# A change to a kernel

A Trainium2 kernel in Tile for eight cores. Each change is traced through the code before it is run; then its result is given, and at the end why.

## The inputs

From the reference program:

~~~python
kernel_name = 'mk_seq_postln_d1_jaxref_r4_a9acad'
~~~

The reference program's inputs, by name, type and shape, before any split over the cores:

~~~text
L0_attn_x: bfloat16 [4, 1024, 256]
L0_attn_W_qkv: bfloat16 [768, 256]
L0_attn_W_out: bfloat16 [256, 256]
L0_ffn_shared_w1: bfloat16 [1024, 256]
L0_ffn_shared_b1: bfloat16 [1024]
L0_ffn_shared_w2: bfloat16 [256, 1024]
L0_ffn_shared_b2: bfloat16 [256]
L0_ffn_router_w: bfloat16 [8, 256]
L0_ffn_router_b: bfloat16 [8]
L0_ffn_spec_w1: bfloat16 [8, 1024, 256]
L0_ffn_spec_b1: bfloat16 [8, 1024]
L0_ffn_spec_w2: bfloat16 [8, 256, 1024]
L0_ffn_spec_b2: bfloat16 [8, 256]
~~~

## The kernel

This version passes the check below.

~~~python
import numpy as np
import ml_dtypes
import concourse.tile as tile
import concourse.bass as bass
from concourse import mybir
BF = mybir.dt.bfloat16
F16 = mybir.dt.float16
F32 = mybir.dt.float32
I32 = mybir.dt.int32
U32 = mybir.dt.uint32
AF = mybir.ActivationFunctionType
ALU = mybir.AluOpType
AX = mybir.AxisListType
ET = mybir.EngineType
PSUM = bass.MemoryType.PSUM
NT = 4
NE = 8
LN_EPS = 1e-5
def input_shard_spec():
    return {"L0_attn_x": (("core_a", "core_b"), None, None)}
def _tables():
    p = np.arange(128)
    ident = np.eye(128)
    tri = (p[:, None] < p[None, :]).astype(np.float64)
    head = (p[:, None] // 16 == p[None, :] // 16).astype(np.float64)
    head8 = (p[:, None] // 16 == np.arange(8)[None, :]).astype(np.float64)
    ex = np.zeros((128, 2, 128))
    for j in range(2):
        for h in range(8):
            ex[8 * j + h, j, 16 * h:16 * h + 16] = -1.0
    cb = np.concatenate([ident, tri, head, head8, ex.reshape(128, 256)], 1)
    cb = cb.astype(ml_dtypes.bfloat16)
    io8 = np.tile(np.arange(8)[None], (128, 8))
    tm = np.tile(np.repeat(128.0 * (np.arange(8) % 4), 8)[None], (128, 1))
    cf = np.concatenate([io8, tm, p[:, None], np.ones((128, 8)), np.full((128, 1), -0.5),
                         np.full((128, 4), np.e)], 1).astype(np.float32)
    mb = np.zeros((2, 128, 1), np.float32)
    mb[0] = -3e38
    return cb, cf, mb
def kernel(tc, ins, outs):
    nc = tc.nc
    x = ins["L0_attn_x"][0]
    wqkv = ins["L0_attn_W_qkv"]
    wout = ins["L0_attn_W_out"]
    sw1, sb1 = ins["L0_ffn_shared_w1"], ins["L0_ffn_shared_b1"]
    sw2, sb2 = ins["L0_ffn_shared_w2"], ins["L0_ffn_shared_b2"]
    rw, rb = ins["L0_ffn_router_w"], ins["L0_ffn_router_b"]
    ew1, eb1 = ins["L0_ffn_spec_w1"], ins["L0_ffn_spec_b1"]
    ew2, eb2 = ins["L0_ffn_spec_w2"], ins["L0_ffn_spec_b2"]
    out = outs[0].rearrange("b (h t p) d -> (b h) t p d", h=2, p=128)
    tcb, tcf, tmb = _tables()
    dcb, dcf, dmb = (nc.inline_tensor(a, name=n) for a, n in ((tcb, "tcb"), (tcf, "tcf"), (tmb, "tmb")))
    from contextlib import ExitStack
    with ExitStack() as st:
        cst = st.enter_context(tc.tile_pool(name="cst", bufs=1))
        wrk = st.enter_context(tc.tile_pool(name="wrk", bufs=4))
        pmm = st.enter_context(tc.tile_pool(name="pmm", bufs=3, space=PSUM))
        pxg = st.enter_context(tc.tile_pool(name="pxg", bufs=1, space=PSUM))
        pyp = st.enter_context(tc.tile_pool(name="pyp", bufs=2, space=PSUM))
        pac = st.enter_context(tc.tile_pool(name="pac", bufs=1, space=PSUM))
        def mm(shape, dt=F32):
            return pmm.tile(shape, dt, tag="mm", name="mm")
        def yp(shape, dt=F32):
            return pyp.tile(shape, dt, tag="yp", name="yp")
        wqkvT = cst.tile([128, 2, 768], BF, name="wqkvT")
        xT = cst.tile([128, 2, 1024], BF, name="xT")
        woT = cst.tile([128, 2, 272], BF, name="woT")
        mb = cst.tile([128, 1], F32, name="mb")
        cb = cst.tile([128, tcb.shape[1]], BF, name="cb")
        cf = cst.tile([128, tcf.shape[1]], F32, name="cf")
        won = cst.tile([128, 2, 256], BF, name="won")
        rwn = cst.tile([8, 256], BF, name="rwn")
        b1n = cst.tile([72, 128], BF, name="b1n")
        b2n = cst.tile([9, 256], BF, name="b2n")
        rbb = cst.tile([128, 8], BF, name="rbb")
        nc.sync.dma_start_transpose(out=xT[:], in_=x[:, :])
        nc.sync.dma_start_transpose(out=wqkvT[:], in_=wqkv[:, :])
        nc.sync.dma_start_transpose(out=woT[:, :, 0:256], in_=wout[:, :])
        nc.scalar.dma_start(out=cb[:], in_=dcb[:, :])
        nc.scalar.dma_start(out=rwn[:], in_=rw[:, :])
        nc.scalar.dma_start(out=won[:], in_=wout[:, :].rearrange("(k p) f -> p k f", p=128))
        nc.scalar.dma_start(out=cf[:], in_=dcf[:, :])
        nc.scalar.dma_start(out=rbb[:], in_=rb[:].partition_broadcast(128))
        nc.scalar.dma_start(out=b1n[0:64], in_=eb1[:, :].rearrange("e (c p) -> (e c) p", p=128))
        nc.scalar.dma_start(out=b1n[64:72], in_=sb1[:].rearrange("(c p) -> c p", p=128))
        nc.scalar.dma_start(out=b2n[0:8], in_=eb2[:, :])
        nc.scalar.dma_start(out=b2n[8:9], in_=sb2[:].rearrange("(o f) -> o f", o=1))
        hp_ = nc.gpsimd.partition_id() % 2
        nc.gpsimd.dma_start(out=mb[:], in_=dmb[bass.ds(hp_, 1)].rearrange("o p f -> (o p) f"))
        hf = nc.tensor.partition_id() % 2
        own = [bass.ds(hf * 512 + t * 128, 128) for t in range(NT)]
        ownall = bass.ds(hf * 512, 512)
        w1 = [cst.tile([128, 2, 1024], BF, name=f"w1_{e}") for e in range(NE + 1)]
        w2 = [cst.tile([128, 8, 256], BF, name=f"w2_{e}") for e in range(NE + 1)]
        nc.sync.dma_start_transpose(out=w1[NE][:], in_=sw1[:, :])
        nc.sync.dma_start_transpose(out=w2[NE][:], in_=sw2[:, :])
        for e in range(NE):
            nc.sync.dma_start_transpose(out=w1[e][:], in_=ew1[e])
            nc.sync.dma_start_transpose(out=w2[e][:], in_=ew2[e])
        ident = cb[:, 0:128]
        tri = cb[:, 128:256]
        bd = cb[:, 256:392]
        hd8 = cb[:, 384:392]
        ex = cb[:, 392:648].rearrange("p (j c) -> p j c", j=2)
        io8 = cf[:, 0:64].rearrange("p (a b) -> p a b", b=8)
        tmul = cf[:, 64:128].rearrange("p (a b) -> p a b", b=8)
        pcol = cf[:, 128:129]
        one8 = cf[:, 129:137]
        mhalf = cf[:, 137:138]
        econ = cf[:, 138:142]
        va = cst.tile([128, 8, 2, 136], BF, name="va")
        ones = cst.tile([128, 128], BF, name="ones")
        iot = cst.tile([128, 513], F16, name="iot")
        yst = [cst.tile([128, 2, 512], BF, name=f"yst{i}") for i in range(2)]
        comb = cst.tile([128, NT, 9], BF, name="comb")
        snap = cst.tile([128, NT, 2, 144], BF, name="snap")
        nc.gpsimd.memset(va[:, :, :, 128:136], 1.0)
        nc.gpsimd.memset(ones[:], 1.0)
        nc.gpsimd.iota(iot[:], pattern=[[1, 513]], base=0, channel_multiplier=0, allow_small_or_imprecise_dtypes=True)
        nc.gpsimd.memset(comb[:], 1.0)
        for y_ in yst:
            nc.gpsimd.memset(y_[:], 0.0)
        for t in range(NT):
            nc.gpsimd.tensor_copy(snap[:, t, :, 136:144], hd8.unsqueeze(1).to_broadcast([128, 2, 8]))
        io0 = iot[:, 0:512]
        io1 = iot[:, 1:513]
        nc.scalar.preload_act_table(AF.Exp)
        def proj(alloc, cols, toks):
            ps = alloc([128, 2, 256])
            for i in range(2):
                for k in range(2):
                    nc.tensor.matmul(ps[:, i, :], lhsT=xT[:, k, toks[i]], rhs=wqkvT[:, k, cols], start=(k == 0), stop=(k == 1))
            return ps
        Q, K, V = slice(0, 256), slice(256, 512), slice(512, 768)
        pre = [slice(t * 128, (t + 1) * 128) for t in range(NT)]
        mx = cst.tile([128, NT, 16], BF, name="mx")
        for i in range(2):
            q = proj(mm, Q, own[2 * i:2 * i + 2])
            nc.vector.tensor_reduce(mx[:, 2 * i:2 * i + 2, :].rearrange("p t h -> p (t h)"),
                                    q[:].rearrange("p t (h d) -> p (t h) d", d=16), axis=AX.X, op=ALU.max)
        kk = cst.tile([128, 8, 256], BF, name="kk")
        def kv(i, toks, bias):
            kp = proj(mm, K, toks)
            ko = kk[:, 2 * i:2 * i + 2, :]
            if bias is None:
                nc.scalar.activation(ko, kp[:], AF.Exp)
            else:
                nc.scalar.activation(ko, kp[:], AF.Exp, bias=bias)
            vp = proj(yp, V, toks)
            for a in range(2):
                (nc.vector.tensor_copy if a == 0 else nc.scalar.copy)(
                    va[:, 2 * i + a, :, 0:128], vp[:, a, :].rearrange("p (j c) -> p j c", j=2))
        run2 = pxg.tile([128, 512], F32, tag="xg", name="run")
        run = run2[:, 0:272].rearrange("p (j c) -> p j c", j=2)
        def accum(t):
            for j in range(2):
                nc.tensor.matmul(run[:, j, :], lhsT=kk[:, t, j * 128:(j + 1) * 128], rhs=va[:, t, j, :],
                                 start=(t == 0 and j == 0), stop=False, skip_group_check=True)
        kv(0, pre[0:2], mb[:])
        kv(1, pre[2:4], mb[:])
        mxp = mm([16, 512], BF)
        for t in range(NT):
            nc.tensor.transpose(mxp[:, t * 128:(t + 1) * 128], mx[:, t, :], ident)
        mxT = cst.tile([16, 512], BF, name="mxT")
        nc.vector.tensor_copy(mxT[:], mxp[:])
        kv(2, own[0:2], None)
        qT = pac.tile([128, 2, 512], F32, tag="acc", name="qT")
        eT = cst.tile([128, 2, 512], BF, name="eT")
        for j in range(2):
            for k in range(2):
                nc.tensor.matmul(qT[:, j, :], lhsT=wqkvT[:, k, j * 128:(j + 1) * 128], rhs=xT[:, k, ownall], start=(k == 0), stop=False)
        for j in range(2):
            nc.tensor.matmul(qT[:, j, :], lhsT=ex[0:16, j, :], rhs=mxT[:], start=False, stop=True)
            nc.scalar.activation(eT[:, j, :], qT[:, j, :], AF.Exp)
        kv(3, own[2:4], None)
        for t in range(4):
            accum(t)
        hs = cst.tile([128, NT, 2, 136], BF, name="hs")
        bdb = bd.unsqueeze(1).to_broadcast([128, 2, 136])
        def snapshot(t):
            nc.vector.tensor_tensor(snap[:, t, :, 0:136], run, bdb, op=ALU.mult)
            hp = yp([128, 2, 136])
            for j in range(2):
                nc.tensor.matmul(hp[:, j, :], lhsT=kk[0:64, 4 + t, j * 128:(j + 1) * 128], rhs=va[0:64, 4 + t, j, :],
                                 start=(j == 0), stop=True, skip_group_check=True)
            nc.vector.tensor_tensor(hs[:, t], hp[:], bdb, op=ALU.mult)
            if t < NT - 1:
                accum(4 + t)
        rwT = cst.tile([128, 2, 8], BF, name="rwT")
        glo = cst.tile([128, 2, 8], BF, name="glo")
        srw = cst.tile([128, 8], F32, name="srw")
        rbf = cst.tile([128, 8], F32, name="rbf")
        b1T = cst.tile([128, 72], F32, name="b1T")
        def fold():
            rwp = mm([128, 2, 8], BF)
            for k in range(2):
                nc.tensor.transpose(rwp[:, k, :], rwn[:, k * 128:(k + 1) * 128], ident[0:8, 0:8])
            nc.vector.tensor_copy(rwT[:], rwp[:])
            gp = mm([128, 3, 8])
            for j in range(2):
                for k in range(2):
                    nc.tensor.matmul(gp[:, j, :], lhsT=won[:, k, j * 128:(j + 1) * 128], rhs=rwT[:, k, :],
                                     start=(j == 0 and k == 0), stop=(k == 1), skip_group_check=True)
            for k in range(2):
                nc.tensor.matmul(gp[:, 2, :], lhsT=ones[:], rhs=rwT[:, k, :], start=False, stop=(k == 1), skip_group_check=True)
            nc.vector.tensor_copy(woT[:, :, 256:264], gp[:, 0:2, :])
            nc.vector.tensor_tensor(glo[:], gp[:, 0:2, :], woT[:, :, 256:264], op=ALU.subtract)
            nc.vector.tensor_copy(srw[:], gp[:, 2, :])
            nc.gpsimd.tensor_copy(rbf[:], rbb[:])
            b1p = mm([128, 72], BF)
            nc.tensor.transpose(b1p[:], b1n[:], ident[0:72, 0:72])
            nc.vector.tensor_copy(b1T[:], b1p[:])
        aT = cst.tile([128, 2, 512], BF, name="aT")
        x1 = cst.tile([128, NT, 256], BF, name="x1")
        x1T = cst.tile([128, 2, 512], BF, name="x1T")
        lg = cst.tile([128, NT, 8], F32, name="lg")
        m8 = cst.tile([128, NT, 8], F32, name="m8")
        i8 = cst.tile([128, NT, 8], U32, name="i8")
        ats, zs, mvs, rss = {}, {}, {}, {}
        def stA(t):
            num = mm([128, 2, 144])
            for j in range(2):
                nc.tensor.matmul(num[:, j, :], lhsT=eT[:, j, pre[t]], rhs=snap[:, t, j, :], start=(j == 0), stop=False, skip_group_check=True)
            for j in range(2):
                nc.tensor.matmul(num[64:128, j, 0:136], lhsT=eT[:, j, t * 128 + 64:t * 128 + 128], rhs=hs[:, t, j, :], start=False, stop=True, skip_group_check=True)
            ds_ = wrk.tile([128, 2, 8], F32, name="ds")
            nc.vector.tensor_scalar(ds_[:], num[:, :, 136:144], scalar1=4e-6, scalar2=None, op0=ALU.mult)
            nc.vector.tensor_tensor(ds_[:], num[:, :, 128:136], ds_[:], op=ALU.max)
            rc = wrk.tile([128, 2, 8], F32, name="rc")
            nc.vector.reciprocal(rc[:], ds_[:])
            at = wrk.tile([128, 2, 8, 16], BF, name="at")
            nc.vector.tensor_tensor(at[:], num[:, :, 0:128].rearrange("p j (h e) -> p j h e", e=16),
                                    rc[:].unsqueeze(3).to_broadcast([128, 2, 8, 16]), op=ALU.mult)
            ats[t] = at
        def stB(t):
            if t % 2 == 0:
                zs[t // 2] = pac.tile([128, 2, 512], F32, tag="acc", name="zz")
            z = zs[t // 2][:, t % 2, 0:264]
            for k in range(2):
                nc.tensor.matmul(z[:, k * 128:(k + 1) * 128], lhsT=xT[:, k, own[t]], rhs=ident, start=(k == 0), stop=False, skip_group_check=True)
                nc.tensor.matmul(z[:, 256:264], lhsT=xT[:, k, own[t]], rhs=rwT[:, k, :], start=False, stop=False, skip_group_check=True)
            ap_ = yp([128, 2, 128], BF)
            for j in range(2):
                nc.tensor.transpose(ap_[:, j, :], ats[t][:, j].rearrange("p h e -> p (h e)"), ident)
            nc.scalar.copy(aT[:, :, pre[t]], ap_[:])
            for j in range(2):
                nc.tensor.matmul(z, lhsT=aT[:, j, pre[t]], rhs=woT[:, j, 0:264], start=False, stop=False, skip_group_check=True)
            for j in range(2):
                nc.tensor.matmul(z[:, 256:264], lhsT=aT[:, j, pre[t]], rhs=glo[:, j, :], start=False, stop=(j == 1), skip_group_check=True)
        def stats(ps):
            bs = wrk.tile([128, 6], F32, name="bs")
            nc.vector.bn_stats(bs[:], ps)
            mv = wrk.tile([128, 2], F32, name="mv")
            nc.vector.bn_aggr(mv[:], bs[:])
            ve = wrk.tile([128, 1], F32, name="ve")
            nc.gpsimd.tensor_scalar(ve[:], mv[:, 1:2], scalar1=LN_EPS, scalar2=1.0, op0=ALU.add, op1=ALU.mult)
            rs = wrk.tile([128, 1], F32, name="rs")
            nc.gpsimd.tensor_tensor(rs[:], ve[:], mhalf, op=ALU.pow)
            return mv, rs
        def stC(t):
            mvs[t], rss[t] = stats(zs[t // 2][:, t % 2, 0:256])
        def stD(t):
            z, mv, rs = zs[t // 2][:, t % 2, 0:264], mvs[t], rss[t]
            nc.vector.tensor_scalar(x1[:, t, :], z[:, 0:256], scalar1=mv[:, 0:1], scalar2=rs[:], op0=ALU.subtract, op1=ALU.mult)
            l1 = wrk.tile([128, 8], F32, name="l1")
            nc.vector.scalar_tensor_tensor(l1[:], in0=srw[:], scalar=mv[:, 0:1], in1=z[:, 256:264], op0=ALU.mult, op1=ALU.subtract, reverse1=True)
            nc.vector.scalar_tensor_tensor(lg[:, t, :], in0=l1[:], scalar=rs[:], in1=rbf[:], op0=ALU.mult, op1=ALU.add)
            nc.vector.max(m8[:, t, :], lg[:, t, :])
            nc.vector.max_index(i8[:, t, :], m8[:, t, :], lg[:, t, :])
            xp = mm([128, 2, 128], BF)
            for k in range(2):
                nc.tensor.transpose(xp[:, k, :], x1[:, t, k * 128:(k + 1) * 128], ident)
            nc.scalar.copy(x1T[:, :, pre[t]], xp[:])
        snapshot(0)
        fold()
        snapshot(1)
        stA(0)
        snapshot(2)
        stA(1)
        stB(0)
        snapshot(3)
        stC(0)
        stA(2)
        stB(1)
        stD(0)
        stC(1)
        stA(3)
        stB(2)
        stD(1)
        stC(2)
        stB(3)
        stD(2)
        stC(3)
        stD(3)
        nc.scalar.preload_act_table(AF.Gelu_apprx_tanh)
        mk = cst.tile([128, 2, NT, 8], BF, name="mk")
        for c in range(2):
            nc.vector.tensor_tensor(mk[:, c], io8[:, 0:4, :], i8[:, :, c:c + 1].to_broadcast([128, NT, 8]), op=ALU.is_equal)
        msum = cst.tile([128, NT, 8], BF, name="msum")
        nc.vector.tensor_tensor(msum[:], mk[:, 0], mk[:, 1], op=ALU.add)
        rk = yp([128, 5, 8])
        ms2 = msum[:].rearrange("p t e -> p (t e)")
        rk2 = rk[:].rearrange("p t e -> p (t e)")
        for t in range(NT):
            nc.tensor.matmul(rk2[:, 32:40], lhsT=ones[:], rhs=ms2[:, 8 * t:8 * t + 8], start=(t == 0), stop=(t == NT - 1), skip_group_check=True)
        nc.tensor.matmul(rk2[:, 0:32], lhsT=tri, rhs=ms2, start=False, stop=False, skip_group_check=True)
        for t in range(1, NT):
            nc.tensor.matmul(rk2[:, 8 * t:32], lhsT=ones[:], rhs=ms2[:, 0:32 - 8 * t], start=False, stop=(t == NT - 1), skip_group_check=True)
        c8 = cst.tile([128, 8], F32, name="c8")
        off = cst.tile([128, 8], F32, name="off")
        rg = cst.tile([128, 16], I32, name="rg")
        rm = cst.tile([128, NT, 8], F32, name="rm")
        nc.vector.tensor_copy(c8[:], rk2[:, 32:40])
        nc.vector.tensor_scalar(rg[:, 0:8], c8[:], scalar1=96.0, scalar2=3.0, op0=ALU.max, op1=ALU.add)
        nc.vector.tensor_single_scalar(rg[:, 0:8], rg[:, 0:8], -4, op=ALU.bitwise_and)
        nc.vector.scalar_tensor_tensor(rm[:].rearrange("p t e -> p (t e)"), in0=rk2[:, 0:32], scalar=1.0, in1=ms2, op0=ALU.add, op1=ALU.mult)
        rgo = cst.tile([128, 8], I32, name="rgo")
        why = "counts are clamped to 96..512 by max() and by the 512 tokens of a core; offsets are prefix sums of counts that total 1024"
        def ld(eng, ap, lo, hi):
            return nc.values_load(ap, engines=[eng], min_val=lo, max_val=hi, skip_runtime_bounds_check_because=why)
        def regs(e):
            r = {}
            for eng, obj in ((ET.DVE, nc.vector), (ET.PE, nc.tensor), (ET.Activation, nc.scalar)):
                n = ld(eng, rg[0:1, e:e + 1], 96, 512)
                s1 = obj.shape_register(e)
                obj.move_shape([s1], [[(1, n)]])
                r[eng] = s1
            return r
        hsh = cst.tile([128, 8, 512], BF, name="hsh")
        hx = [cst.tile([128, 8, 512], BF, name=f"hx{i}") for i in range(2)]
        xg = [cst.tile([128, 2, 512], BF, name=f"xg{i}") for i in range(2)]
        yall = cst.tile([128, 2, 1536], BF, name="yall")
        R = {}
        def up_sh(c):
            up = mm([128, 512])
            for k in range(2):
                nc.tensor.matmul(up[:], lhsT=w1[NE][:, k, c * 128:(c + 1) * 128], rhs=x1T[:, k, :], start=(k == 0), stop=(k == 1))
            nc.scalar.activation(hsh[:, c, :], up[:], AF.Gelu_apprx_tanh, bias=b1T[:, 64 + c:65 + c])
        def hot(e):
            v1 = R[e][ET.DVE]
            r = []
            for t in range(NT):
                o = wrk.tile([128, 512], BF, name="oh", bufs=8)
                nc.vector.tensor_scalar(o[:].shape_from_register(v1), io1.shape_from_register(v1), scalar1=rm[:, t, e:e + 1], scalar2=None, op0=ALU.is_equal)
                r.append(o)
            return r
        def disp(e, k, oh):
            pe, v1 = R[e][ET.PE], R[e][ET.DVE]
            ps = pxg.tile([128, 512], F32, tag="xg", name="xgp")
            for t in range(NT):
                nc.tensor.matmul(ps[:].shape_from_register(pe), lhsT=x1[:, t, k * 128:(k + 1) * 128],
                                 rhs=oh[t][:].shape_from_register(pe), start=(t == 0), stop=(t == NT - 1))
            nc.vector.tensor_copy(xg[e % 2][:, k, :].shape_from_register(v1), ps[:].shape_from_register(v1))
        def upc(e, c):
            pe, ac = R[e][ET.PE], R[e][ET.Activation]
            up = mm([128, 512])
            for k in range(2):
                nc.tensor.matmul(up[:].shape_from_register(pe), lhsT=w1[e][:, k, c * 128:(c + 1) * 128],
                                 rhs=xg[e % 2][:, k, :].shape_from_register(pe), start=(k == 0), stop=(k == 1))
            nc.scalar.activation(hx[e % 2][:, c, :].shape_from_register(ac), up[:].shape_from_register(ac), AF.Gelu_apprx_tanh, bias=b1T[:, e * 8 + c:e * 8 + c + 1])
        def down(e):
            pe, v1 = R[e][ET.PE], R[e][ET.DVE]
            for k in range(2):
                ps = yp([128, 512])
                for c in range(8):
                    nc.tensor.matmul(ps[:].shape_from_register(pe), lhsT=w2[e][:, c, k * 128:(k + 1) * 128],
                                     rhs=hx[e % 2][:, c, :].shape_from_register(pe), start=(c == 0), stop=(c == 7))
                    if c % 2 == 1 and c < 7:
                        yield
                nc.vector.tensor_copy(yst[e % 2][:, k, :].shape_from_register(v1), ps[:].shape_from_register(v1))
                yield
            eng, obj = (ET.Pool, nc.gpsimd) if e < NE - 1 else (ET.DVE, nc.vector)
            o = ld(eng, rgo[0:1, e:e + 1], 0, 1024)
            obj.tensor_copy(yall[:, :, bass.ds(o, 512)], yst[e % 2][:])
        R[0] = regs(0)
        oh = hot(0)
        w = cst.tile([128, 2, NT], F32, name="w")
        e2 = cst.tile([128, NT], F32, name="e2")
        for c in range(4):
            up_sh(c)
        disp(0, 0, oh)
        for c in range(4, 8):
            up_sh(c)
        disp(0, 1, oh)
        acc = pac.tile([128, NT, 256], F32, tag="acc", name="acc")
        def down_sh():
            for c in range(8):
                for t in range(NT):
                    nc.tensor.matmul(acc[:, t, :], lhsT=hsh[:, c, t * 128:(t + 1) * 128], rhs=w2[NE][:, c, :],
                                     start=(c == 0 and t % 2 == 0), stop=False, skip_group_check=True)
                yield
        nc.gpsimd.tensor_tensor(e2[:], m8[:, :, 1], m8[:, :, 0], op=ALU.subtract)
        nc.gpsimd.tensor_tensor(e2[:], econ, e2[:], op=ALU.pow)
        nc.gpsimd.tensor_scalar(w[:, 0], e2[:], scalar1=1.0, scalar2=1.0, op0=ALU.add, op1=ALU.mult)
        nc.vector.reciprocal(w[:, 0], w[:, 0])
        nc.vector.tensor_tensor(w[:, 1], e2[:], w[:, 0], op=ALU.mult)
        nc.vector.tensor_tensor_scan(off[:], data0=one8, data1=c8[:], initial=0.0, op0=ALU.mult, op1=ALU.add)
        nc.vector.tensor_tensor(off[:], off[:], c8[:], op=ALU.subtract)
        nc.vector.tensor_copy(rgo[:], off[:])
        sel = cst.tile([128, 8, 512], BF, name="sel")
        mts = cst.tile([128, 24], F32, name="mts")
        tk = cst.tile([128, 8], F32, name="tk")
        cT = cst.tile([9, 512], BF, name="cT")
        def tables():
            cw = cst.tile([128, 2, NT, 8], F32, name="cw")
            for c in range(2):
                nc.vector.tensor_tensor(cw[:, c], mk[:, c], w[:, c].unsqueeze(2).to_broadcast([128, NT, 8]), op=ALU.mult)
            nc.vector.tensor_tensor(comb[:, :, 0:8], cw[:, 0], cw[:, 1], op=ALU.add)
            dst = cst.tile([128, NT, 8], F32, name="dst")
            nc.vector.tensor_tensor(dst[:], rm[:], off[:].unsqueeze(1).to_broadcast([128, NT, 8]), op=ALU.add)
            dsel = cst.tile([128, 2, NT, 8], F32, name="dsel")
            dd = cst.tile([128, 8], F32, name="dd")
            for c in range(2):
                nc.vector.tensor_tensor(dsel[:, c], dst[:], mk[:, c], op=ALU.mult)
            nc.vector.tensor_reduce(dd[:], dsel[:].rearrange("p c t e -> p (c t) e"), axis=AX.X, op=ALU.add)
            di = cst.tile([128, 8], I32, name="di")
            nc.vector.tensor_scalar(di[:], dd[:], scalar1=-1.0, scalar2=None, op0=ALU.add)
            qi = cst.tile([128, 8], I32, name="qi")
            bi = cst.tile([128, 8], I32, name="bi")
            qf = cst.tile([128, 8], F32, name="qf")
            nc.vector.tensor_single_scalar(qi[:], di[:], 127, op=ALU.bitwise_and)
            nc.vector.tensor_single_scalar(bi[:], di[:], 7, op=ALU.arith_shift_right)
            nc.vector.tensor_copy(qf[:], qi[:])
            bm = cst.tile([128, 8, 8], F32, name="bm")
            nc.vector.tensor_tensor(bm[:], io8, bi[:].unsqueeze(2).to_broadcast([128, 8, 8]), op=ALU.is_equal)
            rr = cst.tile([128, 8, 3, 8], BF, name="rr")
            nc.gpsimd.tensor_scalar(rr[:, :, 0, :], bm[:], scalar1=pcol, scalar2=1.0, op0=ALU.mult, op1=ALU.mult)
            nc.gpsimd.tensor_tensor(rr[:, :, 1, :], bm[:], tmul, op=ALU.mult)
            nc.gpsimd.tensor_tensor(rr[:, :, 2, :], bm[:], w[:].rearrange("p c t -> p (c t)").unsqueeze(2).to_broadcast([128, 8, 8]), op=ALU.mult)
            yield
            cp = mm([9, 512], BF)
            for t in range(NT):
                nc.tensor.transpose(cp[:, t * 128:(t + 1) * 128], comb[:, t, :], ident)
            nc.vector.tensor_copy(cT[:], cp[:])
            qoh = cst.tile([128, 8, 128], BF, name="qoh")
            for i in range(8):
                nc.vector.tensor_scalar(qoh[:, i, :], io0[:, 0:128], scalar1=qf[:, i:i + 1], scalar2=None, op0=ALU.is_equal)
            yield
            for t in range(NT):
                nc.tensor.matmul(acc[:, t, :], lhsT=cT[:, t * 128:(t + 1) * 128], rhs=b2n[:], start=False, stop=False, skip_group_check=True)
                for k in range(2):
                    nc.tensor.matmul(acc[:, t, k * 128:(k + 1) * 128], lhsT=x1T[:, k, t * 128:(t + 1) * 128], rhs=ident, start=False, stop=False, skip_group_check=True)
            yield
            mt = mm([128, 24])
            for i in range(8):
                nc.tensor.matmul(mt[:], lhsT=qoh[:, i, :], rhs=rr[:, i].rearrange("p a b -> p (a b)"), start=(i == 0), stop=(i == 7))
            nc.vector.tensor_copy(mts[:], mt[:])
            nc.vector.tensor_tensor(tk[:], mts[:, 0:8], mts[:, 8:16], op=ALU.add)
        tb = tables()
        R[1] = regs(1)
        prev = down_sh()
        for e in range(NE):
            nxt = hot(e + 1) if e + 1 < NE else None
            for c in range(8):
                upc(e, c)
                next(prev, None)
                if nxt and c == 1:
                    disp(e + 1, 0, nxt)
                if nxt and c == 4:
                    disp(e + 1, 1, nxt)
                if c == 5 and e + 2 < NE:
                    R[e + 2] = regs(e + 2)
                if e == 1 and c % 2 == 0:
                    next(tb, None)
            for _ in prev:
                pass
            prev = down(e)
            if e == 1:
                for _ in tb:
                    pass
            if e >= 2:
                for b in ((e - 2,) if e < NE - 1 else (5, 6, 7)):
                    nc.gpsimd.tensor_scalar(sel[:, b, :], io0, scalar1=tk[:, b:b + 1], scalar2=mts[:, 16 + b:17 + b], op0=ALU.is_equal, op1=ALU.mult)
        for _ in prev:
            pass
        ybs = []
        for b in range(8):
            tp = (mm if b % 2 else yp)([128, 2, 128], BF)
            for k in range(2):
                nc.tensor.transpose(tp[:, k, :], yall[:, k, b * 128:(b + 1) * 128], ident)
            yb = wrk.tile([128, 256], BF, name="yb", bufs=8)
            (nc.scalar.copy if b % 2 else nc.vector.tensor_copy)(yb[:], tp[:].rearrange("p k c -> p (k c)"))
            ybs.append(yb)
        every = [cst.tile([128, 8, 256], BF, name=f"ev{t}") for t in range(NT)]
        fin = cst.tile([128, NT, 256], BF, name="fin")
        def norm(t):
            mv, rs = mvs[t], rss[t]
            nc.vector.tensor_scalar(fin[:, t, :], acc[:, t, :], scalar1=mv[:, 0:1], scalar2=rs[:], op0=ALU.subtract, op1=ALU.mult)
        for t in range(NT):
            for b in range(8):
                nc.tensor.matmul(acc[:, t, :], lhsT=sel[:, b, t * 128:(t + 1) * 128], rhs=ybs[b][:], start=False, stop=(b == 7), skip_group_check=True)
            mvs[t], rss[t] = stats(acc[:, t, :])
            if t:
                norm(t - 1)
        norm(NT - 1)
        with tc.collective(replica_groups=[list(range(8))], shared_outs=[e[:] for e in every], sems=NT) as cc:
            for t in range(NT):
                cc.remote_dma_broadcast_einops(every[t][:], fin[:, t, :], remote_sem=cc.sems[t], repeat="R p f -> S p R f")
            for t in range(NT):
                cc.wait_inc(cc.sems[t], 16, acquire=[every[t][:]])
        for t in range(NT):
            nc.sync.dma_start(out=out[:, t].rearrange("r p d -> p r d"), in_=every[t][:])
~~~

## The check

Each version is built for the chip and then run in the instruction-level simulator with its race detector on. The run must end, and the outputs must be finite and agree with the reference within bounds. A version can fail by a data race, a semaphore race, a deadlock, NaN or inf, wrong values, a read of memory that it has not written, or a refusal by the build. The simulator fills memory that was never written with NaN and refuses most reads of bytes that still belong to an earlier tile. Tile gives a tile its slot at its first write; tiles of one tag take their slots in the order in which the code first writes them, while other ready work may be reordered; a deadlock over slots is found when the kernel is built.

## Change 1, to the kernel above

~~~diff
--- before.py
+++ after.py
@@ -58,6 +58,8 @@
         pxg = st.enter_context(tc.tile_pool(name="pxg", bufs=1, space=PSUM))
         pyp = st.enter_context(tc.tile_pool(name="pyp", bufs=2, space=PSUM))
         pac = st.enter_context(tc.tile_pool(name="pac", bufs=1, space=PSUM))
+        order = ExitStack()
+        order.enter_context(tc.manual_schedule())
         def mm(shape, dt=F32):
             return pmm.tile(shape, dt, tag="mm", name="mm")
         def yp(shape, dt=F32):
@@ -73,8 +75,9 @@
         b1n = cst.tile([72, 128], BF, name="b1n")
         b2n = cst.tile([9, 256], BF, name="b2n")
         rbb = cst.tile([128, 8], BF, name="rbb")
+        nc.sync.dma_start_transpose(out=wqkvT[:, :, 0:256], in_=wqkv[0:256, :])
         nc.sync.dma_start_transpose(out=xT[:], in_=x[:, :])
-        nc.sync.dma_start_transpose(out=wqkvT[:], in_=wqkv[:, :])
+        nc.sync.dma_start_transpose(out=wqkvT[:, :, 256:768], in_=wqkv[256:768, :])
         nc.sync.dma_start_transpose(out=woT[:, :, 0:256], in_=wout[:, :])
         nc.scalar.dma_start(out=cb[:], in_=dcb[:, :])
         nc.scalar.dma_start(out=rwn[:], in_=rw[:, :])
@@ -90,6 +93,11 @@
         hf = nc.tensor.partition_id() % 2
         own = [bass.ds(hf * 512 + t * 128, 128) for t in range(NT)]
         ownall = bass.ds(hf * 512, 512)
+        wz = cst.tile([128, 512], BF, name="wz")
+        nc.vector.memset(wz[:], 0.0)
+        for i in range(12):
+            wp = yp([128, 512])
+            nc.tensor.matmul(wp[:], lhsT=wz[:, 0:128], rhs=wz[:], start=True, stop=True)
         w1 = [cst.tile([128, 2, 1024], BF, name=f"w1_{e}") for e in range(NE + 1)]
         w2 = [cst.tile([128, 8, 256], BF, name=f"w2_{e}") for e in range(NE + 1)]
         nc.sync.dma_start_transpose(out=w1[NE][:], in_=sw1[:, :])
@@ -114,17 +122,18 @@
         yst = [cst.tile([128, 2, 512], BF, name=f"yst{i}") for i in range(2)]
         comb = cst.tile([128, NT, 9], BF, name="comb")
         snap = cst.tile([128, NT, 2, 144], BF, name="snap")
+        rbf = cst.tile([128, 8], F32, name="rbf")
         nc.gpsimd.memset(va[:, :, :, 128:136], 1.0)
+        for t in range(NT):
+            nc.gpsimd.tensor_copy(snap[:, t, :, 136:144], hd8.unsqueeze(1).to_broadcast([128, 2, 8]))
         nc.gpsimd.memset(ones[:], 1.0)
+        nc.gpsimd.tensor_copy(rbf[:], rbb[:])
         nc.gpsimd.iota(iot[:], pattern=[[1, 513]], base=0, channel_multiplier=0, allow_small_or_imprecise_dtypes=True)
         nc.gpsimd.memset(comb[:], 1.0)
         for y_ in yst:
             nc.gpsimd.memset(y_[:], 0.0)
-        for t in range(NT):
-            nc.gpsimd.tensor_copy(snap[:, t, :, 136:144], hd8.unsqueeze(1).to_broadcast([128, 2, 8]))
         io0 = iot[:, 0:512]
         io1 = iot[:, 1:513]
-        nc.scalar.preload_act_table(AF.Exp)
         def proj(alloc, cols, toks):
             ps = alloc([128, 2, 256])
             for i in range(2):
@@ -138,8 +147,12 @@
             q = proj(mm, Q, own[2 * i:2 * i + 2])
             nc.vector.tensor_reduce(mx[:, 2 * i:2 * i + 2, :].rearrange("p t h -> p (t h)"),
                                     q[:].rearrange("p t (h d) -> p (t h) d", d=16), axis=AX.X, op=ALU.max)
+        qT = pac.tile([128, 2, 512], F32, tag="acc", name="qT")
+        for j in range(2):
+            for k in range(2):
+                nc.tensor.matmul(qT[:, j, :], lhsT=wqkvT[:, k, j * 128:(j + 1) * 128], rhs=xT[:, k, ownall], start=(k == 0), stop=False)
         kk = cst.tile([128, 8, 256], BF, name="kk")
-        def kv(i, toks, bias):
+        def kv(i, toks, bias, copy):
             kp = proj(mm, K, toks)
             ko = kk[:, 2 * i:2 * i + 2, :]
             if bias is None:
@@ -147,49 +160,46 @@
             else:
                 nc.scalar.activation(ko, kp[:], AF.Exp, bias=bias)
             vp = proj(yp, V, toks)
-            for a in range(2):
-                (nc.vector.tensor_copy if a == 0 else nc.scalar.copy)(
-                    va[:, 2 * i + a, :, 0:128], vp[:, a, :].rearrange("p (j c) -> p j c", j=2))
+            copy(va[:, 2 * i:2 * i + 2, :, 0:128], vp[:].rearrange("p t (j c) -> p t j c", j=2))
         run2 = pxg.tile([128, 512], F32, tag="xg", name="run")
         run = run2[:, 0:272].rearrange("p (j c) -> p j c", j=2)
         def accum(t):
             for j in range(2):
                 nc.tensor.matmul(run[:, j, :], lhsT=kk[:, t, j * 128:(j + 1) * 128], rhs=va[:, t, j, :],
                                  start=(t == 0 and j == 0), stop=False, skip_group_check=True)
-        kv(0, pre[0:2], mb[:])
-        kv(1, pre[2:4], mb[:])
+        kv(0, pre[0:2], mb[:], nc.vector.tensor_copy)
         mxp = mm([16, 512], BF)
         for t in range(NT):
             nc.tensor.transpose(mxp[:, t * 128:(t + 1) * 128], mx[:, t, :], ident)
         mxT = cst.tile([16, 512], BF, name="mxT")
         nc.vector.tensor_copy(mxT[:], mxp[:])
-        kv(2, own[0:2], None)
-        qT = pac.tile([128, 2, 512], F32, tag="acc", name="qT")
+        kv(1, pre[2:4], mb[:], nc.vector.tensor_copy)
+        accum(0)
+        accum(1)
         eT = cst.tile([128, 2, 512], BF, name="eT")
         for j in range(2):
-            for k in range(2):
-                nc.tensor.matmul(qT[:, j, :], lhsT=wqkvT[:, k, j * 128:(j + 1) * 128], rhs=xT[:, k, ownall], start=(k == 0), stop=False)
+            nc.tensor.matmul(qT[:, j, :], lhsT=ex[0:16, j, :], rhs=mxT[:], start=False, stop=True)
+        kv(2, own[0:2], None, nc.scalar.copy)
         for j in range(2):
-            nc.tensor.matmul(qT[:, j, :], lhsT=ex[0:16, j, :], rhs=mxT[:], start=False, stop=True)
             nc.scalar.activation(eT[:, j, :], qT[:, j, :], AF.Exp)
-        kv(3, own[2:4], None)
-        for t in range(4):
-            accum(t)
+        accum(2)
+        accum(3)
+        kv(3, own[2:4], None, nc.vector.tensor_copy)
         hs = cst.tile([128, NT, 2, 136], BF, name="hs")
         bdb = bd.unsqueeze(1).to_broadcast([128, 2, 136])
         def snapshot(t):
             nc.vector.tensor_tensor(snap[:, t, :, 0:136], run, bdb, op=ALU.mult)
+            if t < NT - 1:
+                accum(4 + t)
+        def half(t):
             hp = yp([128, 2, 136])
             for j in range(2):
                 nc.tensor.matmul(hp[:, j, :], lhsT=kk[0:64, 4 + t, j * 128:(j + 1) * 128], rhs=va[0:64, 4 + t, j, :],
                                  start=(j == 0), stop=True, skip_group_check=True)
             nc.vector.tensor_tensor(hs[:, t], hp[:], bdb, op=ALU.mult)
-            if t < NT - 1:
-                accum(4 + t)
         rwT = cst.tile([128, 2, 8], BF, name="rwT")
         glo = cst.tile([128, 2, 8], BF, name="glo")
         srw = cst.tile([128, 8], F32, name="srw")
-        rbf = cst.tile([128, 8], F32, name="rbf")
         b1T = cst.tile([128, 72], F32, name="b1T")
         def fold():
             rwp = mm([128, 2, 8], BF)
@@ -206,7 +216,6 @@
             nc.vector.tensor_copy(woT[:, :, 256:264], gp[:, 0:2, :])
             nc.vector.tensor_tensor(glo[:], gp[:, 0:2, :], woT[:, :, 256:264], op=ALU.subtract)
             nc.vector.tensor_copy(srw[:], gp[:, 2, :])
-            nc.gpsimd.tensor_copy(rbf[:], rbb[:])
             b1p = mm([128, 72], BF)
             nc.tensor.transpose(b1p[:], b1n[:], ident[0:72, 0:72])
             nc.vector.tensor_copy(b1T[:], b1p[:])
@@ -257,41 +266,66 @@
             rs = wrk.tile([128, 1], F32, name="rs")
             nc.gpsimd.tensor_tensor(rs[:], ve[:], mhalf, op=ALU.pow)
             return mv, rs
+        ml = cst.tile([128, NT, 2], F32, name="ml")
+        rl = cst.tile([128, NT], F32, name="rl")
         def stC(t):
-            mvs[t], rss[t] = stats(zs[t // 2][:, t % 2, 0:256])
-        def stD(t):
-            z, mv, rs = zs[t // 2][:, t % 2, 0:264], mvs[t], rss[t]
-            nc.vector.tensor_scalar(x1[:, t, :], z[:, 0:256], scalar1=mv[:, 0:1], scalar2=rs[:], op0=ALU.subtract, op1=ALU.mult)
-            l1 = wrk.tile([128, 8], F32, name="l1")
-            nc.vector.scalar_tensor_tensor(l1[:], in0=srw[:], scalar=mv[:, 0:1], in1=z[:, 256:264], op0=ALU.mult, op1=ALU.subtract, reverse1=True)
-            nc.vector.scalar_tensor_tensor(lg[:, t, :], in0=l1[:], scalar=rs[:], in1=rbf[:], op0=ALU.mult, op1=ALU.add)
-            nc.vector.max(m8[:, t, :], lg[:, t, :])
-            nc.vector.max_index(i8[:, t, :], m8[:, t, :], lg[:, t, :])
+            z = zs[t // 2][:, t % 2, 0:256]
+            bs = wrk.tile([128, 6], F32, name="bs")
+            nc.vector.bn_stats(bs[:], z)
+            nc.vector.bn_aggr(ml[:, t, :], bs[:])
+            ve = wrk.tile([128, 1], F32, name="ve")
+            nc.gpsimd.tensor_scalar(ve[:], ml[:, t, 1:2], scalar1=LN_EPS, scalar2=1.0, op0=ALU.add, op1=ALU.mult)
+            nc.gpsimd.tensor_tensor(rl[:, t:t + 1], ve[:], mhalf, op=ALU.pow)
+        def stX(t):
+            z = zs[t // 2][:, t % 2, 0:256]
+            if t < 2:
+                nb = wrk.tile([128, 1], F32, name="nb")
+                nc.gpsimd.tensor_scalar(nb[:], ml[:, t, 0:1], scalar1=rl[:, t:t + 1], scalar2=-1.0, op0=ALU.mult, op1=ALU.mult)
+                nc.scalar.activation(x1[:, t, :], z, AF.Identity, bias=nb[:], scale=rl[:, t:t + 1])
+            else:
+                nc.vector.tensor_scalar(x1[:, t, :], z, scalar1=ml[:, t, 0:1], scalar2=rl[:, t:t + 1], op0=ALU.subtract, op1=ALU.mult)
             xp = mm([128, 2, 128], BF)
             for k in range(2):
                 nc.tensor.transpose(xp[:, k, :], x1[:, t, k * 128:(k + 1) * 128], ident)
             nc.scalar.copy(x1T[:, :, pre[t]], xp[:])
+        def logit(i):
+            t0, t1 = 2 * i, 2 * i + 2
+            sm = wrk.tile([128, 2, 8], F32, name="sm")
+            nc.gpsimd.tensor_tensor(sm[:], srw[:].unsqueeze(1).to_broadcast([128, 2, 8]), ml[:, t0:t1, 0:1].to_broadcast([128, 2, 8]), op=ALU.mult)
+            l1 = wrk.tile([128, 2, 8], F32, name="l1")
+            nc.vector.tensor_tensor(l1[:], zs[i][:, :, 256:264], sm[:], op=ALU.subtract)
+            nc.vector.tensor_tensor(l1[:], l1[:], rl[:, t0:t1].unsqueeze(2).to_broadcast([128, 2, 8]), op=ALU.mult)
+            nc.vector.tensor_tensor(lg[:, t0:t1, :], l1[:], rbf[:].unsqueeze(1).to_broadcast([128, 2, 8]), op=ALU.add)
+            for t in range(t0, t1):
+                nc.vector.max(m8[:, t, :], lg[:, t, :])
+                nc.vector.max_index(i8[:, t, :], m8[:, t, :], lg[:, t, :])
+        half(0)
+        fold()
+        half(1)
         snapshot(0)
-        fold()
+        stA(0)
         snapshot(1)
-        stA(0)
-        snapshot(2)
+        half(2)
         stA(1)
         stB(0)
-        snapshot(3)
-        stC(0)
+        snapshot(2)
+        half(3)
         stA(2)
         stB(1)
-        stD(0)
+        stC(0)
+        snapshot(3)
+        stA(3)
+        stX(0)
         stC(1)
-        stA(3)
         stB(2)
-        stD(1)
+        stX(1)
+        stB(3)
+        logit(0)
         stC(2)
-        stB(3)
-        stD(2)
         stC(3)
-        stD(3)
+        stX(2)
+        stX(3)
+        logit(1)
         nc.scalar.preload_act_table(AF.Gelu_apprx_tanh)
         mk = cst.tile([128, 2, NT, 8], BF, name="mk")
         for c in range(2):
@@ -468,9 +502,9 @@
             if e == 1:
                 for _ in tb:
                     pass
-            if e >= 2:
-                for b in ((e - 2,) if e < NE - 1 else (5, 6, 7)):
-                    nc.gpsimd.tensor_scalar(sel[:, b, :], io0, scalar1=tk[:, b:b + 1], scalar2=mts[:, 16 + b:17 + b], op0=ALU.is_equal, op1=ALU.mult)
+            if 2 <= e < 6:
+                for b in (2 * e - 4, 2 * e - 3):
+                    nc.vector.tensor_scalar(sel[:, b, :], io0, scalar1=tk[:, b:b + 1], scalar2=mts[:, 16 + b:17 + b], op0=ALU.is_equal, op1=ALU.mult)
         for _ in prev:
             pass
         ybs = []
@@ -493,6 +527,7 @@
             if t:
                 norm(t - 1)
         norm(NT - 1)
+        order.close()
         with tc.collective(replica_groups=[list(range(8))], shared_outs=[e[:] for e in every], sems=NT) as cc:
             for t in range(NT):
                 cc.remote_dma_broadcast_einops(every[t][:], fin[:, t, :], remote_sem=cc.sems[t], repeat="R p f -> S p R f")
~~~

### Trace

1. Hunks in order.
- `order.enter_context(tc.manual_schedule())` is opened after the pools. It is closed by `order.close()` before the collective.
- The transposing load of `wqkvT` is split into columns 0:256 and 256:768.
- `wz` and twelve warm-up matmuls are added; the matmuls' output tiles `wp` go into tag "yp".
- The Pool setup is reordered and `rbf` moves up. The Exp preload is removed.
- `qT` (tag "acc") is first written right after the two q projections. `kv` gets a `copy` argument. `accum` and `kv` are interleaved anew.
- `snapshot` is split into `snapshot` and `half`.
- `stD` becomes `stX` and `logit`; statistics go to `ml` and `rl`. The call order of the stages changes.
- `sel` moves from Pool to Vector, two blocks per expert for e = 2..5.

2. Weight split. `in_=wqkv[0:256, :]` fills columns 0:256 (Q). `wqkv[256:768, :]` fills the other 512. Together they cover 768, so no column stays NaN. All the transposes are issued from `nc.sync`, so they form one transposing stream, and the Trainium skill's corruption warning concerns two streams.

3. Warm-up. `wz` is memset on Vector before the first matmul reads it. Each `wp` is [128,512] fp32, one bank, written with `start=True` and never read. Tag "yp" has 2 slots, so wp2 waits only for wp0's matmul, earlier on PE. The next "yp" users are the V projections, and their first matmul has `start=(k == 0)`.

4. Setup on Pool. `rbf` reads `rbb`, loaded by `nc.scalar.dma_start(out=rbb[:], ...)` above. The `snap` columns 136:144 read `hd8` from `cb`, also loaded above. Both reads have earlier writers. Does removing the Exp preload matter? The build puts a table load before each activation that needs one, so only time is lost.

5. Attention front. `qT` is [128,2,512] fp32, 2 banks; each `j` has its own bank, opened at k=0 and closed by the `ex` matmul. `mxT` is written by Vector before that. `run` opens at `accum(0)`, after kv(0) wrote `kk` and `va` blocks 0 and 1; accum(2) and accum(3) follow kv(1). The tokens of kv(2) and kv(3) feed kk blocks 4..7, first read by `half(0)` and by `accum(4)` in `snapshot(0)`; both come after kv(3). The combined copy `vp[:].rearrange("p t (j c) -> p t j c", j=2)` has shape 128x2x2x128 on both sides.

6. Snapshot order. `snapshot(t)` reads `run`, then accum(4+t) adds to it. snapshot(0) sees pre blocks 0..3, snapshot(1) adds block 4, snapshot(3) comes after block 6. stA(0) follows half(0) and snapshot(0); stA(1) follows snapshot(1) and half(1); stA(2) follows snapshot(2), half(2); stA(3) follows snapshot(3), half(3). Every `snap` and `hs` slice is written before its read.

7. New arithmetic. Scalar path: `Identity(rl*z - ml*rl)` equals (z-mean)*rstd. `logit` computes z - srw*mean, then times rl, plus rbf; the old line with `reverse1=True` gave the same. Pool operands `srw`, `ml`, `rl` are in SBUF. Each Vector instruction reading `zs` has one PSUM tensor input. `ml[:, t, :]` and `rl` are written by `stC(t)` before `stX(t)`, and stC(2), stC(3) precede logit(1).

8. PSUM budget: pmm 3 + pxg 1 + pyp 2 + pac one slot of [128,2,512] fp32 (4 KiB, 2 banks) = 8 banks. So `pac` with `bufs=1` holds exactly one of qT, zs[0], zs[1], acc at a time. First hand-over: zs[0] is first written in stB(0), after the last `qT` read, `nc.scalar.activation(eT...)`, in written order. That one is free.

9. Second hand-over: zs[1] is allocated in stB(2), and its first write is `nc.tensor.matmul(z[:, k * 128:(k + 1) * 128], ...)`, the first PE instruction of stB(2). Which reads of zs[0] stand before and after that call? The list runs stC(0), snapshot(3), stA(3), stX(0), stC(1), stB(2), stX(1), stB(3), logit(0). stC(0), stX(0) and stC(1) come before. stX(1), which reads `zs[0][:, 1, 0:256]`, and logit(0), which reads `zs[0][:, :, 256:264]`, come after.

10. Does that close a cycle in written order? PE: the first matmul of stB(2) must wait for release of zs[0], hence for stX(1)'s read. That read has t=1, so it is `nc.scalar.activation(x1[:, t, :], z, AF.Identity, ...)` on Scalar. Scalar in written order: stB(2)'s `nc.scalar.copy(aT[:, :, pre[t]], ap_[:])`, then stX(1)'s activation. The copy needs the `ap_` transposes, which PE issues after the blocked matmul. So PE waits for Scalar's activation, Scalar sits in the copy ahead of it, and the copy waits for PE. Scalar's queue is strict FIFO. The cycle is closed.

11. Was the old order open to the same thing? There, stB(2) also preceded stD(1), but stD(1) read zs[0] on Vector, stB(2) has no Vector instruction, and the scheduler could move ready work. Now the read is on Scalar, and the `manual_schedule` region covers the calls. The body of `manual_schedule` is not printed; its name and the variable `order` say that the written order is kept. If reordering were still permitted, stX(1)'s activation could go ahead of the copy, since it needs only stC(1) and `nb`.

12. logit(0) alone would not cycle through Vector: its operands come from Pool and earlier PE work, and no Vector instruction of stB(2) or stB(3) stands before it. It still is a second late read of zs[0] behind the first write of zs[1]. Later, acc's first write in `down_sh` comes after logit(1), so the third hand-over is free.

13. Remaining places. `sel`: e=2..5 give blocks 0..7, each once; `tk` and `mts` are finished at e==1, when `tb` is drained. `io0` and `sel` are legal on Vector. `norm` takes `mvs` and `rss` from `stats` of the final loop, so dropping them from stC leaves no stale key.

14. Weighing. The arithmetic, initialisation and spaces hold. One fault stands out: the single "acc" slot is requested by stB(2) while its present owner still has a Scalar read written behind stB(2)'s own Scalar copy. With written order kept, no schedule escapes. The forecast is a deadlock over a slot, found at build. The only doubt is how strictly `manual_schedule` keeps the order.

Verdict before the run: it deadlocks (chance of passing: 6 in 100).

### Result

The version deadlocked.

~~~text
concourse.bass_interp.DeadlockException: Deadlock detected!
Tile zz_460 (needed by I-461, InstMatmult from kernel.py::249) is waiting for a slot of tag 'acc' of pool 'pac' (bufs=1); all of that tag's slots are held by zz_384.
If the tiles on a line above must be live at the same time, raise bufs= for their tag or give some of them another tag.
Core 0, ins I-462, InstMatmult from kernel.py::250 deadlocked waiting for instruction I-461, InstMatmult from kernel.py::249 to start in instruction I-462
Core 0, ins I-463, InstMatmult from kernel.py::249 deadlocked waiting for instruction I-462, InstMatmult from kernel.py::250 to start in instruction I-463
Core 0, ins I-463, InstMatmult from kernel.py::249 deadlocked waiting for instruction I-461, InstMatmult from kernel.py::249 to start in instruction I-463
Core 0, ins I-464, InstMatmult from kernel.py::250 deadlocked waiting for instruction I-462, InstMatmult from kernel.py::250 to start in instruction I-464
Core 0, ins I-464, InstMatmult from kernel.py::250 deadlocked waiting for instruction I-461, InstMatmult from kernel.py::249 to start in instruction I-464
Core 0, ins I-466, InstMatmult from kernel.py::253 deadlocked waiting for instruction I-464, InstMatmult from kernel.py::250 to start in instruction I-466
Core 0, ins I-467, InstMatmult from kernel.py::253 deadlocked waiting for instruction I-466, InstMatmult from kernel.py::253 to start in instruction I-467
Core 0, ins I-468, InstTensorCopy from kernel.py::254 deadlocked waiting for instruction I-466, InstMatmult from kernel.py::253 to complete in instruction I-468
Core 0, ins I-468, InstTensorCopy from kernel.py::254 deadlocked waiting for instruction I-467, InstMatmult from kernels/t
~~~

## Trying a fix

Step 10 found this fault. In the message, `zz_460` is zs[1], first written by I-461 in stB(2), and `zz_384` is zs[0], holding the only 'acc' slot. Both late readers, stX(1) and step 12's logit(0), must precede stB(2).

~~~diff
--- before.py
+++ after.py
@@ -318,8 +318,8 @@
         stX(0)
         stC(1)
+        stX(1)
+        logit(0)
         stB(2)
-        stX(1)
         stB(3)
-        logit(0)
         stC(2)
         stC(3)
~~~

Every read of zs[0] now stands before the first write of zs[1]: stX(1) and logit(0) need only stC(0), stC(1), `srw`, `rbf` and finished matmuls, all written earlier. No tile is added, so PSUM stays at 8 banks. The "mm" tiles keep readers ahead of their reuse, and acc still comes after logit(1). What remains is a fault behind the deadlock, in the split weight load, the warm-up tiles or the reworked statistics; none shows in the code. Chance of passing: 88 in 100.

The patched version passed the check.

The pass confirms that the patch cures the fault; the patched version was not run on a chip. The try's "must precede stB(2)" is too strong for logit(0): by step 12 it closes no cycle, and its move changes no engine's written order. Given up: stX(1)'s `xp` transposes and Scalar copy now precede stB(2)'s work, though only the activation had to. The code shows no other place to mend.

## Why change 1 failed

The rule, which the message shows: a one-slot tag gives way only when its holder is released. So, in a fixed order, no use of the old tile may wait, through data or through the written order of any engine, for the new tile's first write. Before the change, `stD(1)` stood behind stB(2) too, but it read `zs[0]` on Vector, where stB(2) has no instruction.

On a chip. The build stops while the instructions are being ordered, so no program exists and nothing reaches a chip.

The trace in hindsight. Step 10 decided it, on the ground of steps 8 and 9, and the message and the pass bear it out. The printed message breaks off at Scalar's copy I-468; that stX(1)'s activation stands behind that copy is read from the code. Recounts agree: 3 + 1 + 2 + 2 = 8 banks, `sel` blocks 0 to 7 once each. Step 11 rested on the unprinted body of `manual_schedule`; the chain, in which transpose I-466, a write to another tile, waits for matmul I-464 to start, fits written order. Step 12, that logit(0) alone would not cycle, assumes that order is kept per engine only; no run tested it, since the patched version moved logit(0) as well. The trace named no second fault, and the patched version showed none.

To carry over. When a change fixes the instruction order or moves a read to another engine, check for each one-slot tag that no use of the old tile waits for the new tile's first write, whether through data or because an instruction on the way stands, on its engine, behind one that depends on that write.
